# A change to a kernel

A Trainium2 kernel in Tile for eight cores. Each change is traced through the code before it is run; then its result is given, and at the end why.

## The inputs

From the reference program:

~~~python
kernel_name = 'mk_early_fusion_d1_tok_img1024_r4_a6e3a4'
~~~

The reference program's inputs, by name, type and shape, before any split over the cores:

~~~text
x: bfloat16 [32, 3, 96, 96]
txt: bfloat16 [32, 77, 256]
L0_tok_W: bfloat16 [256, 768]
L0_tok_b: bfloat16 [256]
L0_tok_cls_token: bfloat16 [1, 1, 256]
L0_tok_pos_enc: bfloat16 [1, 37, 256]
L0_attn_Wq: bfloat16 [256, 1024]
L0_attn_Wk: bfloat16 [256, 1024]
L0_attn_Wv: bfloat16 [256, 1024]
L0_attn_Wo: bfloat16 [1024, 256]
L0_ffn_router_w: bfloat16 [256, 8]
L0_ffn_router_b: bfloat16 [8]
L0_ffn_w1: bfloat16 [8, 256, 1024]
L0_ffn_b1: bfloat16 [8, 1024]
L0_ffn_w2: bfloat16 [8, 1024, 256]
L0_ffn_b2: bfloat16 [8, 256]
~~~

## The kernel

This version passes the check below.

~~~python
from concourse import mybir
import concourse.bass as bass
A = mybir.ActivationFunctionType
ALU = mybir.AluOpType
AX = mybir.AxisListType
BF = mybir.dt.bfloat16
F16 = mybir.dt.float16
F32 = mybir.dt.float32
S = 114
NB = 4
D = 256
NE = 8
CAP = 570
SL = 128
NEG = -1e30
SHIFT = 64
def input_shard_spec():
    return {}
def kernel(tc, ins, outs):
    nc = tc.nc
    out = outs[0]
    PS = bass.MemoryType.PSUM
    groups = [list(range(8))]
    with tc.tile_pool(name="wt", bufs=1) as wp, tc.tile_pool(name="work", bufs=2) as kp, tc.tile_pool(
        name="ps", bufs=2, space=PS
    ) as pp:
        def psum(shape, dt, tag, bufs):
            return pp.tile(shape, dt, tag=tag, name=tag, bufs=bufs)
        wtok = wp.tile([128, 2, 768], BF, name="wtok")
        nc.scalar.dma_start(out=wtok[:], in_=ins["L0_tok_W"].rearrange("(k p) f -> p k f", p=128))
        pid = nc.sync.partition_id()
        X = ins["x"].rearrange("b ch (nh p) w -> ch b p nh w", p=16)
        xs = wp.tile([48, NB, 6, 96], BF, name="xs")
        for j in range(NB):
            for ch in range(3):
                nc.sync.dma_start(
                    out=xs[ch * 16 : ch * 16 + 16, j],
                    in_=X[ch, bass.ds(pid + 8 * j, 1)].rearrange("o p n w -> (o p) n w"),
                )
        base = wp.tile([S, NB, D], BF, name="base")
        gpid = nc.gpsimd.partition_id()
        T = ins["txt"].rearrange("(j c) t d -> c t j d", c=8)
        nc.gpsimd.dma_start(
            out=base[37:S], in_=T[bass.ds(gpid, 1)].rearrange("o t j d -> (o t) j d")
        )
        pos = ins["L0_tok_pos_enc"].rearrange("o t d -> (o t) d")
        nc.scalar.dma_start(out=base[0:37], in_=pos.unsqueeze(1).to_broadcast([37, NB, D]))
        cb = wp.tile([2, D], BF, name="cb")
        nc.scalar.dma_start(out=cb[0:1], in_=ins["L0_tok_cls_token"].rearrange("a b d -> (a b) d"))
        nc.scalar.dma_start(out=cb[1:2], in_=ins["L0_tok_b"][:].unsqueeze(0))
        wqk = wp.tile([128, 2, 2, 1024], BF, name="wqk")
        wv = wp.tile([128, 2, 1024], BF, name="wv")
        wo = wp.tile([128, 8, D], BF, name="wo")
        nc.gpsimd.dma_start(out=wqk[:, 0], in_=ins["L0_attn_Wq"].rearrange("(k p) f -> p k f", p=128))
        nc.gpsimd.dma_start(out=wqk[:, 1], in_=ins["L0_attn_Wk"].rearrange("(k p) f -> p k f", p=128))
        nc.gpsimd.dma_start(out=wv[:], in_=ins["L0_attn_Wv"].rearrange("(k p) f -> p k f", p=128))
        nc.gpsimd.dma_start(out=wo[:], in_=ins["L0_attn_Wo"].rearrange("(k p) f -> p k f", p=128))
        rwb = wp.tile([128, 2, NE], BF, name="rwb")
        nc.gpsimd.dma_start(out=rwb[:], in_=ins["L0_ffn_router_w"].rearrange("(k p) e -> p k e", p=128))
        rbb = wp.tile([128, NE], BF, name="rbb")
        nc.gpsimd.dma_start(out=rbb[:], in_=ins["L0_ffn_router_b"][:].unsqueeze(0).to_broadcast([128, NE]))
        b1r = wp.tile([64, 128], BF, name="b1r")
        nc.gpsimd.dma_start(out=b1r[:], in_=ins["L0_ffn_b1"].rearrange("e (h p) -> (e h) p", p=128))
        b2r = wp.tile([1, NE, D], BF, name="b2r")
        nc.gpsimd.dma_start(out=b2r[:], in_=ins["L0_ffn_b2"][:].unsqueeze(0))
        w1 = wp.tile([128, NE, 2, 1024], BF, name="w1")
        w2 = wp.tile([128, NE, 8, D], BF, name="w2")
        for e in range(NE):
            nc.sync.dma_start(out=w1[:, e], in_=ins["L0_ffn_w1"][e].rearrange("(k p) h -> p k h", p=128))
            nc.sync.dma_start(out=w2[:, e], in_=ins["L0_ffn_w2"][e].rearrange("(h p) d -> p h d", p=128))
        idb = wp.tile([128, 128], BF, name="idb")
        nc.gpsimd.memset(idb[:], 1.0)
        nc.gpsimd.affine_select(out=idb[:], in_=idb[:], pattern=[[-1, 128]], compare_op=ALU.is_equal, fill=0.0, base=0, channel_multiplier=1)
        idh = wp.tile([128, 128], F16, name="idh")
        nc.vector.tensor_copy(idh[:], idb[:])
        idf = wp.tile([128, 128], F32, name="idf")
        nc.vector.tensor_copy(idf[:], idb[:])
        id4 = wp.tile([S, 4, S], BF, name="id4")
        nc.vector.tensor_copy(id4[:], idb[0:S, 0:S].unsqueeze(1).to_broadcast([S, 4, S]))
        ind = wp.tile([2, S], BF, name="ind")
        nc.gpsimd.memset(ind[:], 1.0)
        nc.gpsimd.affine_select(out=ind[:], in_=ind[:], pattern=[[-1, S]], compare_op=ALU.is_ge, fill=0.0, base=0, channel_multiplier=36)
        nc.gpsimd.affine_select(out=ind[:], in_=ind[:], pattern=[[1, S]], compare_op=ALU.is_ge, fill=0.0, base=0, channel_multiplier=-1)
        U = wp.tile([S, S], BF, name="U")
        nc.gpsimd.memset(U[:], 1.0)
        nc.gpsimd.affine_select(out=U[:], in_=U[:], pattern=[[1, S]], compare_op=ALU.is_ge, fill=0.0, base=0, channel_multiplier=-1)
        mT = wp.tile([S, S], BF, name="mT")
        nc.gpsimd.memset(mT[:], 0.0)
        nc.gpsimd.affine_select(out=mT[:], in_=mT[:], pattern=[[1, S]], compare_op=ALU.is_ge, fill=NEG, base=0, channel_multiplier=-1)
        blk = wp.tile([8, 8, S], BF, name="blk")
        nc.gpsimd.memset(blk[:], 1.0)
        nc.gpsimd.affine_select(out=blk[:], in_=blk[:], pattern=[[-1, 8], [0, S]], compare_op=ALU.is_equal, fill=0.0, base=0, channel_multiplier=1)
        ones = wp.tile([128, 128], BF, name="ones")
        nc.gpsimd.memset(ones[:], 1.0)
        epst = wp.tile([128, 1], F32, name="epst")
        nc.gpsimd.memset(epst[:], 1e-5)
        iot = wp.tile([S, SL, NE], F16, name="iot")
        nc.gpsimd.iota(iot[:], pattern=[[1, SL], [0, NE]], base=0, channel_multiplier=0, allow_small_or_imprecise_dtypes=True)
        tbl = wp.tile([128, 8, 8, 32], F32, name="tbl")
        nc.gpsimd.memset(tbl[:], 1.0)
        nc.gpsimd.affine_select(out=tbl[:], in_=tbl[:], pattern=[[1, 8], [-1, 8], [0, 32]], compare_op=ALU.is_gt, fill=0.0, base=0, channel_multiplier=0)
        sel = wp.tile([128, 8, 32], F32, name="sel")
        vpid = nc.vector.partition_id()
        nc.vector.tensor_copy(sel[:], tbl[:, bass.ds(vpid, 1)].rearrange("p o r e -> p (o r) e"))
        rwf = wp.tile([128, 2, NE], F32, name="rwf")
        nc.vector.tensor_copy(rwf[:], rwb[:])
        rbf = wp.tile([128, NE], F32, name="rbf")
        nc.vector.tensor_copy(rbf[:], rbb[:])
        b1T = wp.tile([128, 64], F32, name="b1T")
        pb = psum([128, 64], BF, "mm", 2)
        nc.tensor.transpose(pb[:], b1r[:], idb[0:64, 0:64])
        nc.vector.tensor_copy(b1T[:], pb[:])
        WT = wp.tile([112, 8, D], BF, name="WT")
        nc.vector.memset(WT[32:64], 0.0)
        for half in range(2):
            for q in range(4):
                pw = psum([48, 2, D], BF, "mm", 2)
                for i in range(2):
                    p2 = half * 8 + q * 2 + i
                    for db in range(2):
                        nc.tensor.transpose(
                            pw[:, i, db * 128 : db * 128 + 128],
                            wtok[:, db].rearrange("p (c e) -> p e c", e=16)[:, p2],
                            idb[:],
                        )
                nc.any.tensor_copy(WT[half * SHIFT : half * SHIFT + 48, q * 2 : q * 2 + 2], pw[:])
        xp = wp.tile([112, NB, 8, 37], BF, name="xp")
        nc.vector.memset(xp[:], 0.0)
        r1 = wp.tile([S, NB, D], F32, name="r1")
        xnT = wp.tile([128, 2, NB, S], F16, name="xnT")
        def ln_stats(src, name):
            st = kp.tile([S, 6], F32, name=name + "st")
            nc.vector.bn_stats(st[:], src)
            mv = kp.tile([S, 2], F32, name=name + "mv")
            nc.vector.bn_aggr(mv[:], st[:])
            rs = kp.tile([S, 1], F32, name=name + "rs")
            nc.scalar.activation(rs[:], mv[:, 1:2], A.Ln, bias=epst[0:S])
            nc.scalar.activation(rs[:], rs[:], A.Exp, scale=-0.5)
            return mv, rs
        for b in range(NB):
            for half in range(2):
                nc.vector.tensor_copy(
                    xp[half * SHIFT : half * SHIFT + 48, b, :, 1:37].rearrange("p e (h w) -> p h w e", h=6),
                    xs[:, b].rearrange("p h (w e) -> p h w e", e=16)[:, :, :, half * 8 : half * 8 + 8],
                )
            ph = psum([S, D], F32, "sc", 2)
            nc.tensor.matmul(ph[:], lhsT=idb[0:S, 0:S], rhs=base[:, b], start=True, stop=False)
            for q in range(8):
                nc.tensor.matmul(ph[0:37], lhsT=xp[:, b, q], rhs=WT[:, q], start=False, stop=False)
            nc.tensor.matmul(ph[:], lhsT=ind[:], rhs=cb[:], start=False, stop=True)
            mv, rs = ln_stats(ph[:], "l1")
            xn = kp.tile([S, D], F16, name="xn")
            nc.vector.tensor_scalar(out=xn[:], in0=ph[:], scalar1=mv[:, 0:1], scalar2=rs[:], op0=ALU.subtract, op1=ALU.mult)
            rp = kp.tile([S, 1], F32, name="rp")
            nc.vector.tensor_scalar(out=rp[:], in0=rs[:], scalar1=1.0, scalar2=None, op0=ALU.add)
            nm = kp.tile([S, 1], F32, name="nm")
            nc.vector.scalar_tensor_tensor(out=nm[:], in0=mv[:, 0:1], scalar=-1.0, in1=rs[:], op0=ALU.mult, op1=ALU.mult)
            nc.scalar.activation(r1[:, b], ph[:], A.Identity, bias=nm[:], scale=rp[:])
            pt = psum([128, 2, S], F16, "ot", 1)
            for k in range(2):
                nc.tensor.transpose(pt[:, k], xn[:, k * 128 : k * 128 + 128], idh[0:S, 0:S])
            nc.vector.tensor_copy(xnT[:, :, b], pt[:])
        v = wp.tile([S, NB, 16, 65], F16, name="v")
        nc.gpsimd.memset(v[:, :, :, 64:65], 1.0)
        for b in range(NB):
            for n in range(2):
                pv = psum([S, 8, 64], F32, "mm", 2)
                for k in range(2):
                    nc.tensor.matmul(pv[:], lhsT=xnT[:, k, b], rhs=wv[:, k, n * 512 : n * 512 + 512], start=(k == 0), stop=(k == 1))
                nc.any.tensor_copy(v[:, b, n * 8 : n * 8 + 8, 0:64], pv[:])
        oT = wp.tile([128, 8, NB, S], F16, name="oT")
        for hp in range(8):
            qk = []
            for t in range(2):
                pq = psum([128, NB, S], F32, "mm", 2)
                for k in range(2):
                    nc.tensor.matmul(pq[:], lhsT=wqk[:, t, k, hp * 128 : hp * 128 + 128], rhs=xnT[:, k], start=(k == 0), stop=(k == 1))
                sb = kp.tile([128, NB, S], F16, name=f"qk{t}")
                nc.scalar.copy(sb[:], pq[:])
                qk.append(sb)
            sc = []
            nmx = kp.tile([S, 8], BF, name="nmx")
            for h in range(2):
                ps = psum([S, NB, S], F32, "sc", 2)
                nc.tensor.matmul(ps[:], lhsT=mT[:], rhs=id4[:], start=True, stop=True)
                for b in range(NB):
                    nc.tensor.matmul(ps[:, b], lhsT=qk[0][h * 64 : h * 64 + 64, b], rhs=qk[1][h * 64 : h * 64 + 64, b], start=False, stop=True, skip_group_check=True)
                nc.vector.tensor_reduce(out=nmx[:, h * 4 : h * 4 + 4], in_=ps[:], axis=AX.X, op=ALU.max, negate=True)
                sc.append(ps)
            pm = psum([8, S], BF, "ot", 1)
            nc.tensor.transpose(pm[:], nmx[:], idb[0:S, 0:S])
            nmT = kp.tile([8, S], BF, name="nmT")
            nc.vector.tensor_copy(nmT[:], pm[:])
            o = kp.tile([S, NB, 128], F16, name="o")
            for h in range(2):
                nc.tensor.matmul(sc[h][:], lhsT=nmT[:], rhs=blk[:, h * 4 : h * 4 + 4], start=False, stop=True, skip_group_check=True)
                pr = kp.tile([S, NB, S], F16, name="pr")
                nc.scalar.activation(pr[:], sc[h][:], A.Exp, scale=0.125)
                pt = psum([S, NB, S], F16, "pt", 1)
                for b in range(NB):
                    nc.tensor.transpose(pt[:, b], pr[:, b], idh[0:S, 0:S])
                prT = kp.tile([S, NB, S], F16, name="prT")
                nc.vector.tensor_copy(prT[:], pt[:])
                av = psum([S, NB, 65], F32, "av", 2)
                for b in range(NB):
                    nc.tensor.matmul(av[:, b], lhsT=prT[:, b], rhs=v[:, b, hp * 2 + h], start=True, stop=True)
                rc = kp.tile([S, NB], F32, name="rc")
                nc.vector.reciprocal(rc[:], av[:, :, 64])
                nc.vector.tensor_tensor(out=o[:, :, h * 64 : h * 64 + 64], in0=av[:, :, 0:64], in1=rc[:].unsqueeze(2).to_broadcast([S, NB, 64]), op=ALU.mult)
            po = psum([128, NB, S], F16, "ot", 1)
            for b in range(NB):
                nc.tensor.transpose(po[:, b], o[:, b], idh[0:S, 0:S])
            nc.any.tensor_copy(oT[:, hp], po[:])
        h1 = wp.tile([S, NB, D], F32, name="h1")
        z16 = wp.tile([S, NB, D], F16, name="z16")
        lg = wp.tile([S, NB, NE], F32, name="lg")
        m01 = wp.tile([S, NB, NE], BF, name="m01")
        gate = wp.tile([S, NB, NE], F32, name="gate")
        for b in range(NB):
            pw = psum([S, D], F32, "sc", 2)
            for hp in range(8):
                nc.tensor.matmul(pw[:], lhsT=oT[:, hp, b], rhs=wo[:, hp], start=(hp == 0), stop=(hp == 7))
            nc.vector.tensor_tensor(out=h1[:, b], in0=pw[:], in1=r1[:, b], op=ALU.add)
            mv, rs = ln_stats(h1[:, b], "l2")
            z = kp.tile([S, D], F32, name="z")
            nc.vector.tensor_scalar(out=z[:], in0=h1[:, b], scalar1=mv[:, 0:1], scalar2=rs[:], op0=ALU.subtract, op1=ALU.mult)
            nc.gpsimd.tensor_copy(z16[:, b], z[:])
            zt = psum([128, 2, S], F32, "av", 2)
            for k in range(2):
                nc.tensor.transpose(zt[:, k], z[:, k * 128 : k * 128 + 128], idf[0:S, 0:S])
            zT = kp.tile([128, 2, S], F32, name="zT")
            nc.vector.tensor_copy(zT[:], zt[:])
            pl = psum([S, NE], F32, "ot", 1)
            for k in range(2):
                nc.tensor.matmul(pl[:], lhsT=zT[:, k], rhs=rwf[:, k], start=(k == 0), stop=(k == 1))
            nc.vector.tensor_tensor(out=lg[:, b], in0=pl[:], in1=rbf[0:S], op=ALU.add)
            m8 = kp.tile([S, 8], F32, name="m8")
            nc.vector.max(m8[:], lg[:, b])
            nc.vector.tensor_scalar(out=m01[:, b], in0=lg[:, b], scalar1=m8[:, 1:2], scalar2=None, op0=ALU.is_ge)
            ng = kp.tile([S, 1], F32, name="ng")
            nc.vector.tensor_scalar(out=ng[:], in0=m8[:, 0:1], scalar1=-1.0, scalar2=None, op0=ALU.mult)
            sm = kp.tile([S, 1], F32, name="sm")
            nc.scalar.activation(gate[:, b], lg[:, b], A.Exp, bias=ng[:], accum_out=sm[:])
            nc.vector.reciprocal(sm[:], sm[:])
            nc.vector.tensor_scalar(out=gate[:, b], in0=gate[:, b], scalar1=sm[:], scalar2=None, op0=ALU.mult)
        pc = psum([128, 32], F32, "mm", 2)
        nc.tensor.matmul(pc[:], lhsT=ones[0:S], rhs=m01[:].rearrange("p b e -> p (b e)"), start=True, stop=True)
        mine = wp.tile([128, 32], F32, name="mine")
        nc.vector.tensor_copy(mine[:], pc[:])
        pi = psum([S, 32], F32, "mm", 2)
        nc.tensor.matmul(pi[:], lhsT=U[:], rhs=m01[:].rearrange("p b e -> p (b e)"), start=True, stop=True)
        incl = wp.tile([S, 32], F32, name="incl")
        nc.vector.tensor_copy(incl[:], pi[:])
        every = wp.tile([128, 8, 32], F32, name="every")
        with tc.collective(replica_groups=groups, shared_outs=[every[:]], sems=1) as cc:
            (recv,) = cc.sems
            cc.remote_dma_broadcast_einops(every[:], mine[:], remote_sem=recv, repeat="R p f -> S p R f")
            cc.wait_inc(recv, 16, acquire=[every[:]])
        g16 = wp.tile([S, NB, NE], F16, name="g16")
        nc.vector.tensor_copy(g16[:], gate[:])
        def t32(name):
            return wp.tile([128, NB, NE], F32, name=name)
        tot = t32("tot")
        nc.vector.tensor_reduce(out=tot[:].rearrange("p b e -> p (b e)"), in_=every[:].rearrange("p r f -> p f r"), axis=AX.X, op=ALU.add)
        evm = wp.tile([128, 8, 32], F32, name="evm")
        nc.vector.tensor_tensor(out=evm[:], in0=every[:], in1=sel[:], op=ALU.mult)
        off = t32("off")
        nc.vector.tensor_reduce(out=off[:].rearrange("p b e -> p (b e)"), in_=evm[:].rearrange("p r f -> p f r"), axis=AX.X, op=ALU.add)
        nc.vector.tensor_tensor(out=tot[:, 1], in0=tot[:, 0], in1=tot[:, 1], op=ALU.add)
        nc.vector.tensor_tensor(out=tot[:, 2], in0=tot[:, 1], in1=tot[:, 2], op=ALU.add)
        nc.vector.tensor_tensor(out=off[:, 1:4], in0=off[:, 1:4], in1=tot[:, 0:3], op=ALU.add)
        vc = t32("vc")
        nc.vector.tensor_scalar(out=off[:], in0=off[:], scalar1=-1.0, scalar2=float(CAP), op0=ALU.mult, op1=ALU.add)
        nc.vector.scalar_tensor_tensor(out=vc[:].rearrange("p b e -> p (b e)"), in0=off[:].rearrange("p b e -> p (b e)"), scalar=0.0, in1=mine[:], op0=ALU.max, op1=ALU.min)
        lo = t32("lo")
        nc.vector.memset(lo[:, 0], 0.0)
        nc.vector.tensor_copy(lo[:, 1], vc[:, 0])
        nc.vector.tensor_tensor(out=lo[:, 2], in0=vc[:, 0], in1=vc[:, 1], op=ALU.add)
        nc.vector.tensor_tensor(out=lo[:, 3], in0=lo[:, 2], in1=vc[:, 2], op=ALU.add)
        f = lambda t: t[0:S].rearrange("p b e -> p (b e)")
        vm = wp.tile([S, 32], F32, name="vm")
        nc.vector.tensor_tensor(out=vm[:], in0=incl[:], in1=f(vc), op=ALU.is_le)
        nc.vector.tensor_tensor(out=vm[:], in0=vm[:], in1=f(m01), op=ALU.mult)
        sl = wp.tile([S, 32], F32, name="sl")
        nc.vector.tensor_tensor(out=sl[:], in0=incl[:], in1=f(lo), op=ALU.add)
        nc.vector.tensor_tensor(out=sl[:], in0=sl[:], in1=vm[:], op=ALU.mult)
        sl16 = wp.tile([S, NB, NE], F16, name="sl16")
        nc.vector.tensor_scalar(out=f(sl16), in0=sl[:], scalar1=-1.0, scalar2=None, op0=ALU.add)
        Pm = wp.tile([S, NB, SL, NE], F16, name="Pm")
        for b in range(NB):
            nc.vector.tensor_tensor(out=Pm[:, b], in0=iot[:], in1=sl16[:, b].unsqueeze(1).to_broadcast([S, SL, NE]), op=ALU.is_equal)
        xd = wp.tile([128, 2, NE, SL], F16, name="xd")
        for k in range(2):
            for hf in range(2):
                pd = psum([128, 64, NE], F32, "mm", 2)
                for b in range(NB):
                    nc.tensor.matmul(pd[:], lhsT=z16[:, b, k * 128 : k * 128 + 128], rhs=Pm[:, b, hf * 64 : hf * 64 + 64], start=(b == 0), stop=(b == 3))
                nc.any.tensor_copy(xd[:, k, :, hf * 64 : hf * 64 + 64], pd[:].rearrange("p s e -> p e s"))
        pg = psum([128, NE], F32, "ot", 1)
        for e in range(NE):
            for b in range(NB):
                nc.tensor.matmul(pg[:, e : e + 1], lhsT=Pm[:, b, :, e], rhs=g16[:, b, e : e + 1], start=(b == 0), stop=(b == 3))
        gs = wp.tile([128, NE], F32, name="gs")
        nc.vector.tensor_copy(gs[:], pg[:])
        PT = wp.tile([128, NE, NB, S], F16, name="PT")
        for e in range(NE):
            pt = psum([128, NB, S], F16, "pt", 1)
            for b in range(NB):
                nc.tensor.transpose(pt[:, b], Pm[:, b, :, e], idh[0:S, 0:S])
            nc.vector.tensor_copy(PT[:, e], pt[:])
        y16 = wp.tile([128, NE, D], F16, name="y16")
        for e in range(NE):
            hT = kp.tile([128, 8, SL], F16, name="hT")
            for q in range(2):
                p1 = psum([128, 4, SL], F32, "mm", 2)
                for i in range(4):
                    hb = q * 4 + i
                    for k in range(2):
                        nc.tensor.matmul(p1[:, i], lhsT=w1[:, e, k, hb * 128 : hb * 128 + 128], rhs=xd[:, k, e], start=(k == 0), stop=(k == 1))
                    nc.scalar.activation(hT[:, hb], p1[:, i], A.Gelu, bias=b1T[:, e * 8 + hb : e * 8 + hb + 1])
            p2 = psum([128, D], F32, "sc", 2)
            for hb in range(8):
                nc.tensor.matmul(p2[:], lhsT=hT[:, hb], rhs=w2[:, e, hb], start=(hb == 0), stop=False)
            nc.tensor.matmul(p2[:], lhsT=ones[0:1], rhs=b2r[:, e], start=False, stop=True)
            nc.vector.tensor_scalar(out=y16[:, e], in0=p2[:], scalar1=gs[:, e : e + 1], scalar2=None, op0=ALU.mult)
        res = wp.tile([128, NB, D], BF, name="res")
        nc.gpsimd.memset(res[:], 0.0)
        for b in range(NB):
            py = psum([S, D], F32, "av", 2)
            for e in range(NE):
                nc.tensor.matmul(py[:], lhsT=PT[:, e, b], rhs=y16[:, e], start=(e == 0), stop=(e == 7))
            nc.vector.tensor_tensor(out=res[0:S, b], in0=py[:], in1=h1[:, b], op=ALU.add)
        allr = wp.tile([128, 8, NB, D], BF, name="allr")
        with tc.collective(replica_groups=groups, shared_outs=[allr[:]], sems=1) as cc:
            (recv,) = cc.sems
            cc.remote_dma_broadcast_einops(
                allr[:].rearrange("p r b d -> p r (b d)"), res[:].rearrange("p b d -> p (b d)"), remote_sem=recv, repeat="R p f -> S p R f"
            )
            cc.wait_inc(recv, 16, acquire=[allr[:]])
        for b in range(NB):
            nc.sync.dma_start(out=out[8 * b : 8 * b + 8].rearrange("r t d -> t r d"), in_=allr[0:S, :, b])
~~~

## The check

Each version is built for the chip and then run in the instruction-level simulator with its race detector on. The run must end, and the outputs must be finite and agree with the reference within bounds. A version can fail by a data race, a semaphore race, a deadlock, NaN or inf, wrong values, a read of memory that it has not written, or a refusal by the build. The simulator fills memory that was never written with NaN and refuses most reads of bytes that still belong to an earlier tile. Tile gives a tile its slot at its first write; tiles of one tag take their slots in the order in which the code first writes them, while other ready work may be reordered; a deadlock over slots is found when the kernel is built.

## Change 1, to the kernel above

~~~diff
--- before.py
+++ after.py
@@ -26,6 +26,9 @@
     ) as pp:
         def psum(shape, dt, tag, bufs):
             return pp.tile(shape, dt, tag=tag, name=tag, bufs=bufs)
+        idb = wp.tile([128, 128], BF, name="idb")
+        nc.gpsimd.memset(idb[:], 1.0)
+        nc.gpsimd.affine_select(out=idb[:], in_=idb[:], pattern=[[-1, 128]], compare_op=ALU.is_equal, fill=0.0, base=0, channel_multiplier=1)
         wtok = wp.tile([128, 2, 768], BF, name="wtok")
         nc.scalar.dma_start(out=wtok[:], in_=ins["L0_tok_W"].rearrange("(k p) f -> p k f", p=128))
         pid = nc.sync.partition_id()
@@ -40,9 +43,7 @@
         base = wp.tile([S, NB, D], BF, name="base")
         gpid = nc.gpsimd.partition_id()
         T = ins["txt"].rearrange("(j c) t d -> c t j d", c=8)
-        nc.gpsimd.dma_start(
-            out=base[37:S], in_=T[bass.ds(gpid, 1)].rearrange("o t j d -> (o t) j d")
-        )
+        nc.gpsimd.dma_start(out=base[37:S], in_=T[bass.ds(gpid, 1)].rearrange("o t j d -> (o t) j d"))
         pos = ins["L0_tok_pos_enc"].rearrange("o t d -> (o t) d")
         nc.scalar.dma_start(out=base[0:37], in_=pos.unsqueeze(1).to_broadcast([37, NB, D]))
         cb = wp.tile([2, D], BF, name="cb")
@@ -51,70 +52,50 @@
         wqk = wp.tile([128, 2, 2, 1024], BF, name="wqk")
         wv = wp.tile([128, 2, 1024], BF, name="wv")
         wo = wp.tile([128, 8, D], BF, name="wo")
-        nc.gpsimd.dma_start(out=wqk[:, 0], in_=ins["L0_attn_Wq"].rearrange("(k p) f -> p k f", p=128))
-        nc.gpsimd.dma_start(out=wqk[:, 1], in_=ins["L0_attn_Wk"].rearrange("(k p) f -> p k f", p=128))
-        nc.gpsimd.dma_start(out=wv[:], in_=ins["L0_attn_Wv"].rearrange("(k p) f -> p k f", p=128))
-        nc.gpsimd.dma_start(out=wo[:], in_=ins["L0_attn_Wo"].rearrange("(k p) f -> p k f", p=128))
+        nc.sync.dma_start(out=wqk[:, 0], in_=ins["L0_attn_Wq"].rearrange("(k p) f -> p k f", p=128))
+        nc.sync.dma_start(out=wqk[:, 1], in_=ins["L0_attn_Wk"].rearrange("(k p) f -> p k f", p=128))
+        nc.sync.dma_start(out=wv[:], in_=ins["L0_attn_Wv"].rearrange("(k p) f -> p k f", p=128))
+        nc.sync.dma_start(out=wo[:], in_=ins["L0_attn_Wo"].rearrange("(k p) f -> p k f", p=128))
         rwb = wp.tile([128, 2, NE], BF, name="rwb")
-        nc.gpsimd.dma_start(out=rwb[:], in_=ins["L0_ffn_router_w"].rearrange("(k p) e -> p k e", p=128))
+        nc.sync.dma_start(out=rwb[:], in_=ins["L0_ffn_router_w"].rearrange("(k p) e -> p k e", p=128))
         rbb = wp.tile([128, NE], BF, name="rbb")
-        nc.gpsimd.dma_start(out=rbb[:], in_=ins["L0_ffn_router_b"][:].unsqueeze(0).to_broadcast([128, NE]))
+        nc.sync.dma_start(out=rbb[:], in_=ins["L0_ffn_router_b"][:].unsqueeze(0).to_broadcast([128, NE]))
         b1r = wp.tile([64, 128], BF, name="b1r")
-        nc.gpsimd.dma_start(out=b1r[:], in_=ins["L0_ffn_b1"].rearrange("e (h p) -> (e h) p", p=128))
+        nc.sync.dma_start(out=b1r[:], in_=ins["L0_ffn_b1"].rearrange("e (h p) -> (e h) p", p=128))
         b2r = wp.tile([1, NE, D], BF, name="b2r")
-        nc.gpsimd.dma_start(out=b2r[:], in_=ins["L0_ffn_b2"][:].unsqueeze(0))
+        nc.sync.dma_start(out=b2r[:], in_=ins["L0_ffn_b2"][:].unsqueeze(0))
         w1 = wp.tile([128, NE, 2, 1024], BF, name="w1")
         w2 = wp.tile([128, NE, 8, D], BF, name="w2")
         for e in range(NE):
             nc.sync.dma_start(out=w1[:, e], in_=ins["L0_ffn_w1"][e].rearrange("(k p) h -> p k h", p=128))
             nc.sync.dma_start(out=w2[:, e], in_=ins["L0_ffn_w2"][e].rearrange("(h p) d -> p h d", p=128))
-        idb = wp.tile([128, 128], BF, name="idb")
-        nc.gpsimd.memset(idb[:], 1.0)
-        nc.gpsimd.affine_select(out=idb[:], in_=idb[:], pattern=[[-1, 128]], compare_op=ALU.is_equal, fill=0.0, base=0, channel_multiplier=1)
+        nc.scalar.preload_act_table_set("natural_log_exp_and_others")
+        warm = wp.tile([128, 512], BF, name="warm")
+        nc.vector.memset(warm[:], 0.0)
+        pwm = psum([128, 512], F32, "mm", 3)
+        for i in range(9):
+            nc.tensor.matmul(pwm[:], lhsT=warm[:, 0:128], rhs=warm[:], start=True, stop=True)
+        xp = wp.tile([112, NB, 8, 37], BF, name="xp")
+        WT = wp.tile([112, 8, D], BF, name="WT")
+        nc.gpsimd.memset(xp[32:64], 0.0)
+        nc.gpsimd.memset(xp[0:48, :, :, 0:1], 0.0)
+        nc.gpsimd.memset(xp[64:112, :, :, 0:1], 0.0)
+        nc.gpsimd.memset(WT[32:64], 0.0)
         idh = wp.tile([128, 128], F16, name="idh")
         nc.vector.tensor_copy(idh[:], idb[:])
         idf = wp.tile([128, 128], F32, name="idf")
         nc.vector.tensor_copy(idf[:], idb[:])
-        id4 = wp.tile([S, 4, S], BF, name="id4")
-        nc.vector.tensor_copy(id4[:], idb[0:S, 0:S].unsqueeze(1).to_broadcast([S, 4, S]))
         ind = wp.tile([2, S], BF, name="ind")
         nc.gpsimd.memset(ind[:], 1.0)
         nc.gpsimd.affine_select(out=ind[:], in_=ind[:], pattern=[[-1, S]], compare_op=ALU.is_ge, fill=0.0, base=0, channel_multiplier=36)
         nc.gpsimd.affine_select(out=ind[:], in_=ind[:], pattern=[[1, S]], compare_op=ALU.is_ge, fill=0.0, base=0, channel_multiplier=-1)
-        U = wp.tile([S, S], BF, name="U")
-        nc.gpsimd.memset(U[:], 1.0)
-        nc.gpsimd.affine_select(out=U[:], in_=U[:], pattern=[[1, S]], compare_op=ALU.is_ge, fill=0.0, base=0, channel_multiplier=-1)
-        mT = wp.tile([S, S], BF, name="mT")
-        nc.gpsimd.memset(mT[:], 0.0)
-        nc.gpsimd.affine_select(out=mT[:], in_=mT[:], pattern=[[1, S]], compare_op=ALU.is_ge, fill=NEG, base=0, channel_multiplier=-1)
-        blk = wp.tile([8, 8, S], BF, name="blk")
-        nc.gpsimd.memset(blk[:], 1.0)
-        nc.gpsimd.affine_select(out=blk[:], in_=blk[:], pattern=[[-1, 8], [0, S]], compare_op=ALU.is_equal, fill=0.0, base=0, channel_multiplier=1)
-        ones = wp.tile([128, 128], BF, name="ones")
-        nc.gpsimd.memset(ones[:], 1.0)
         epst = wp.tile([128, 1], F32, name="epst")
         nc.gpsimd.memset(epst[:], 1e-5)
-        iot = wp.tile([S, SL, NE], F16, name="iot")
-        nc.gpsimd.iota(iot[:], pattern=[[1, SL], [0, NE]], base=0, channel_multiplier=0, allow_small_or_imprecise_dtypes=True)
-        tbl = wp.tile([128, 8, 8, 32], F32, name="tbl")
-        nc.gpsimd.memset(tbl[:], 1.0)
-        nc.gpsimd.affine_select(out=tbl[:], in_=tbl[:], pattern=[[1, 8], [-1, 8], [0, 32]], compare_op=ALU.is_gt, fill=0.0, base=0, channel_multiplier=0)
-        sel = wp.tile([128, 8, 32], F32, name="sel")
-        vpid = nc.vector.partition_id()
-        nc.vector.tensor_copy(sel[:], tbl[:, bass.ds(vpid, 1)].rearrange("p o r e -> p (o r) e"))
-        rwf = wp.tile([128, 2, NE], F32, name="rwf")
-        nc.vector.tensor_copy(rwf[:], rwb[:])
-        rbf = wp.tile([128, NE], F32, name="rbf")
-        nc.vector.tensor_copy(rbf[:], rbb[:])
-        b1T = wp.tile([128, 64], F32, name="b1T")
-        pb = psum([128, 64], BF, "mm", 2)
-        nc.tensor.transpose(pb[:], b1r[:], idb[0:64, 0:64])
-        nc.vector.tensor_copy(b1T[:], pb[:])
-        WT = wp.tile([112, 8, D], BF, name="WT")
-        nc.vector.memset(WT[32:64], 0.0)
+        twot = wp.tile([128, 1], F32, name="twot")
+        nc.gpsimd.memset(twot[:], 2.0)
         for half in range(2):
             for q in range(4):
-                pw = psum([48, 2, D], BF, "mm", 2)
+                pw = psum([48, 2, D], BF, "mm", 3)
                 for i in range(2):
                     p2 = half * 8 + q * 2 + i
                     for db in range(2):
@@ -123,23 +104,30 @@
                             wtok[:, db].rearrange("p (c e) -> p e c", e=16)[:, p2],
                             idb[:],
                         )
-                nc.any.tensor_copy(WT[half * SHIFT : half * SHIFT + 48, q * 2 : q * 2 + 2], pw[:])
-        xp = wp.tile([112, NB, 8, 37], BF, name="xp")
-        nc.vector.memset(xp[:], 0.0)
+                [nc.vector.tensor_copy, nc.scalar.copy][q % 2](WT[half * SHIFT : half * SHIFT + 48, q * 2 : q * 2 + 2], pw[:])
         r1 = wp.tile([S, NB, D], F32, name="r1")
-        xnT = wp.tile([128, 2, NB, S], F16, name="xnT")
+        rhi = wp.tile([S, NB, D], F16, name="rhi")
+        rlo = wp.tile([S, NB, D], F16, name="rlo")
+        xnT = wp.tile([128, 2, NB, 128], F16, name="xnT")
+        oT = wp.tile([128, 8, NB, 128], F16, name="oT")
+        kT = [wp.tile([128, NB, 128], F16, name=f"kT{i}") for i in range(2)]
+        pr = [wp.tile([S, NB, 128], F16, name=f"pr{i}") for i in range(4)]
+        nc.gpsimd.memset(xnT[:, :, :, S:128], 0.0)
+        for t in kT + pr:
+            nc.gpsimd.memset(t[:, :, S:128], 0.0)
+        nc.gpsimd.memset(oT[:, :, :, S:128], 0.0)
         def ln_stats(src, name):
-            st = kp.tile([S, 6], F32, name=name + "st")
+            st = kp.tile([S, 6], F32, name=name + "st", bufs=4)
             nc.vector.bn_stats(st[:], src)
-            mv = kp.tile([S, 2], F32, name=name + "mv")
+            mv = kp.tile([S, 2], F32, name=name + "mv", bufs=4)
             nc.vector.bn_aggr(mv[:], st[:])
-            rs = kp.tile([S, 1], F32, name=name + "rs")
+            rs = kp.tile([S, 1], F32, name=name + "rs", bufs=4)
             nc.scalar.activation(rs[:], mv[:, 1:2], A.Ln, bias=epst[0:S])
             nc.scalar.activation(rs[:], rs[:], A.Exp, scale=-0.5)
             return mv, rs
         for b in range(NB):
             for half in range(2):
-                nc.vector.tensor_copy(
+                [nc.vector, nc.gpsimd][half].tensor_copy(
                     xp[half * SHIFT : half * SHIFT + 48, b, :, 1:37].rearrange("p e (h w) -> p h w e", h=6),
                     xs[:, b].rearrange("p h (w e) -> p h w e", e=16)[:, :, :, half * 8 : half * 8 + 8],
                 )
@@ -151,113 +139,142 @@
             mv, rs = ln_stats(ph[:], "l1")
             xn = kp.tile([S, D], F16, name="xn")
             nc.vector.tensor_scalar(out=xn[:], in0=ph[:], scalar1=mv[:, 0:1], scalar2=rs[:], op0=ALU.subtract, op1=ALU.mult)
+            pt = psum([128, 2, S], F16, "ot", 1)
+            for k in range(2):
+                nc.tensor.transpose(pt[:, k], xn[:, k * 128 : k * 128 + 128], idh[0:S, 0:S])
+            nc.vector.tensor_copy(xnT[:, :, b, 0:S], pt[:])
             rp = kp.tile([S, 1], F32, name="rp")
-            nc.vector.tensor_scalar(out=rp[:], in0=rs[:], scalar1=1.0, scalar2=None, op0=ALU.add)
+            nc.gpsimd.tensor_scalar(out=rp[:], in0=rs[:], scalar1=1.0, scalar2=None, op0=ALU.add)
             nm = kp.tile([S, 1], F32, name="nm")
-            nc.vector.scalar_tensor_tensor(out=nm[:], in0=mv[:, 0:1], scalar=-1.0, in1=rs[:], op0=ALU.mult, op1=ALU.mult)
+            nc.gpsimd.tensor_tensor(out=nm[:], in0=mv[:, 0:1], in1=rs[:], op=ALU.mult)
+            nc.gpsimd.tensor_scalar(out=nm[:], in0=nm[:], scalar1=-1.0, scalar2=None, op0=ALU.mult)
             nc.scalar.activation(r1[:, b], ph[:], A.Identity, bias=nm[:], scale=rp[:])
-            pt = psum([128, 2, S], F16, "ot", 1)
-            for k in range(2):
-                nc.tensor.transpose(pt[:, k], xn[:, k * 128 : k * 128 + 128], idh[0:S, 0:S])
-            nc.vector.tensor_copy(xnT[:, :, b], pt[:])
+            nc.gpsimd.tensor_copy(rhi[:, b], r1[:, b])
+            nc.gpsimd.tensor_tensor(out=rlo[:, b], in0=r1[:, b], in1=rhi[:, b], op=ALU.subtract)
+        U = wp.tile([S, S], BF, name="U")
+        nc.gpsimd.memset(U[:], 1.0)
+        nc.gpsimd.affine_select(out=U[:], in_=U[:], pattern=[[1, S]], compare_op=ALU.is_ge, fill=0.0, base=0, channel_multiplier=-1)
+        m4 = wp.tile([S, NB, S], BF, name="m4")
+        nc.gpsimd.memset(m4[:], 0.0)
+        nc.gpsimd.affine_select(out=m4[:], in_=m4[:], pattern=[[0, NB], [1, S]], compare_op=ALU.is_ge, fill=NEG, base=0, channel_multiplier=-1)
+        ones = wp.tile([128, 128], BF, name="ones")
+        nc.gpsimd.memset(ones[:], 1.0)
         v = wp.tile([S, NB, 16, 65], F16, name="v")
         nc.gpsimd.memset(v[:, :, :, 64:65], 1.0)
-        for b in range(NB):
-            for n in range(2):
-                pv = psum([S, 8, 64], F32, "mm", 2)
+        def v_proj(n):
+            for b in range(NB):
+                pv = psum([128, 8, 64], F32, "mm", 3)
                 for k in range(2):
                     nc.tensor.matmul(pv[:], lhsT=xnT[:, k, b], rhs=wv[:, k, n * 512 : n * 512 + 512], start=(k == 0), stop=(k == 1))
-                nc.any.tensor_copy(v[:, b, n * 8 : n * 8 + 8, 0:64], pv[:])
-        oT = wp.tile([128, 8, NB, S], F16, name="oT")
+                if b % 2:
+                    nc.scalar.copy(v[:, b, n * 8 : n * 8 + 8, 0:64], pv[0:S])
+                else:
+                    nc.vector.tensor_copy(v[:, b, n * 8 : n * 8 + 8, 0:64], pv[0:S])
         for hp in range(8):
-            qk = []
-            for t in range(2):
-                pq = psum([128, NB, S], F32, "mm", 2)
-                for k in range(2):
-                    nc.tensor.matmul(pq[:], lhsT=wqk[:, t, k, hp * 128 : hp * 128 + 128], rhs=xnT[:, k], start=(k == 0), stop=(k == 1))
-                sb = kp.tile([128, NB, S], F16, name=f"qk{t}")
-                nc.scalar.copy(sb[:], pq[:])
-                qk.append(sb)
-            sc = []
-            nmx = kp.tile([S, 8], BF, name="nmx")
+            pq = psum([128, NB, S], F32, "mm", 3)
+            for k in range(2):
+                nc.tensor.matmul(pq[:], lhsT=wqk[:, 0, k, hp * 128 : hp * 128 + 128], rhs=xnT[:, k, :, 0:S], start=(k == 0), stop=(k == 1))
+            qT = kp.tile([128, NB, S], F16, name="qT")
+            nc.vector.tensor_copy(qT[:], pq[:])
+            pk = psum([128, NB, S], F32, "mm", 3)
+            for k in range(2):
+                nc.tensor.matmul(pk[:], lhsT=wqk[:, 1, k, hp * 128 : hp * 128 + 128], rhs=xnT[:, k, :, 0:S], start=(k == 0), stop=(k == 1))
+            kt = kT[hp % 2]
+            nc.scalar.copy(kt[:, :, 0:S], pk[:])
+            if hp in (0, 3):
+                v_proj(hp // 3)
+            sc = [psum([128, NB, S], F32, "sc", 2) for h in range(2)]
             for h in range(2):
-                ps = psum([S, NB, S], F32, "sc", 2)
-                nc.tensor.matmul(ps[:], lhsT=mT[:], rhs=id4[:], start=True, stop=True)
-                for b in range(NB):
-                    nc.tensor.matmul(ps[:, b], lhsT=qk[0][h * 64 : h * 64 + 64, b], rhs=qk[1][h * 64 : h * 64 + 64, b], start=False, stop=True, skip_group_check=True)
-                nc.vector.tensor_reduce(out=nmx[:, h * 4 : h * 4 + 4], in_=ps[:], axis=AX.X, op=ALU.max, negate=True)
-                sc.append(ps)
-            pm = psum([8, S], BF, "ot", 1)
-            nc.tensor.transpose(pm[:], nmx[:], idb[0:S, 0:S])
-            nmT = kp.tile([8, S], BF, name="nmT")
-            nc.vector.tensor_copy(nmT[:], pm[:])
+                nc.tensor.matmul(sc[h][:], lhsT=idb[0:S], rhs=m4[:], start=True, stop=True)
+            for b in range(NB):
+                for h in range(2):
+                    nc.tensor.matmul(sc[h][:, b], lhsT=kt[h * 64 : h * 64 + 64, b], rhs=qT[h * 64 : h * 64 + 64, b], start=False, stop=True, skip_group_check=True)
             o = kp.tile([S, NB, 128], F16, name="o")
             for h in range(2):
-                nc.tensor.matmul(sc[h][:], lhsT=nmT[:], rhs=blk[:, h * 4 : h * 4 + 4], start=False, stop=True, skip_group_check=True)
-                pr = kp.tile([S, NB, S], F16, name="pr")
-                nc.scalar.activation(pr[:], sc[h][:], A.Exp, scale=0.125)
-                pt = psum([S, NB, S], F16, "pt", 1)
+                p = pr[(hp * 2 + h) % 4]
+                nc.scalar.activation(p[:, :, 0:S], sc[h][0:S], A.Exp, scale=0.125, bias=twot[0:S])
+                av = psum([128, NB, 65], F32, "av", 2)
                 for b in range(NB):
-                    nc.tensor.transpose(pt[:, b], pr[:, b], idh[0:S, 0:S])
-                prT = kp.tile([S, NB, S], F16, name="prT")
-                nc.vector.tensor_copy(prT[:], pt[:])
-                av = psum([S, NB, 65], F32, "av", 2)
-                for b in range(NB):
-                    nc.tensor.matmul(av[:, b], lhsT=prT[:, b], rhs=v[:, b, hp * 2 + h], start=True, stop=True)
-                rc = kp.tile([S, NB], F32, name="rc")
-                nc.vector.reciprocal(rc[:], av[:, :, 64])
-                nc.vector.tensor_tensor(out=o[:, :, h * 64 : h * 64 + 64], in0=av[:, :, 0:64], in1=rc[:].unsqueeze(2).to_broadcast([S, NB, 64]), op=ALU.mult)
+                    nc.tensor.matmul(av[:, b], lhsT=p[:, b], rhs=v[:, b, hp * 2 + h], start=True, stop=True)
+                rc = kp.tile([S, NB], F32, name="rc", bufs=4)
+                nc.vector.reciprocal(rc[:], av[0:S, :, 64])
+                nc.vector.tensor_tensor(out=o[:, :, h * 64 : h * 64 + 64], in0=av[0:S, :, 0:64], in1=rc[:].unsqueeze(2).to_broadcast([S, NB, 64]), op=ALU.mult)
             po = psum([128, NB, S], F16, "ot", 1)
             for b in range(NB):
                 nc.tensor.transpose(po[:, b], o[:, b], idh[0:S, 0:S])
-            nc.any.tensor_copy(oT[:, hp], po[:])
+            nc.vector.tensor_copy(oT[:, hp, :, 0:S], po[:])
+        iot = wp.tile([S, SL, NE], F16, name="iot")
+        nc.gpsimd.iota(iot[:], pattern=[[1, SL], [0, NE]], base=0, channel_multiplier=0, allow_small_or_imprecise_dtypes=True)
+        tbl = wp.tile([128, 8, 8, 32], F32, name="tbl")
+        nc.gpsimd.memset(tbl[:], 1.0)
+        nc.gpsimd.affine_select(out=tbl[:], in_=tbl[:], pattern=[[1, 8], [-1, 8], [0, 32]], compare_op=ALU.is_gt, fill=0.0, base=0, channel_multiplier=0)
+        sel = wp.tile([128, 8, 32], F32, name="sel")
+        nc.gpsimd.tensor_copy(sel[:], tbl[:, bass.ds(gpid, 1)].rearrange("p o r e -> p (o r) e"))
+        rbf = wp.tile([128, NE], F32, name="rbf")
+        nc.gpsimd.tensor_copy(rbf[:], rbb[:])
+        pcm = psum([128, NE], F32, "ot", 1)
+        for k in range(2):
+            nc.tensor.matmul(pcm[:], lhsT=ones[:], rhs=rwb[:, k], start=(k == 0), stop=(k == 1))
+        rwf = wp.tile([128, 2, NE], F32, name="rwf")
+        cm = wp.tile([128, NE], F32, name="cm")
+        nc.scalar.mul(cm[:], pcm[:], -1.0 / 256)
+        for k in range(2):
+            nc.gpsimd.tensor_tensor(out=rwf[:, k], in0=rwb[:, k], in1=cm[:], op=ALU.add)
+        b1T = wp.tile([128, 64], F32, name="b1T")
+        pb = psum([128, 64], BF, "ot", 1)
+        nc.tensor.transpose(pb[:], b1r[:], idb[0:64, 0:64])
+        nc.scalar.copy(b1T[:], pb[:])
+        PT = wp.tile([128, NE, NB, 128], F16, name="PT")
+        nc.gpsimd.memset(PT[:, :, :, S:128], 0.0)
+        res = wp.tile([128, NB, D], BF, name="res")
+        nc.gpsimd.memset(res[96:128], 0.0)
         h1 = wp.tile([S, NB, D], F32, name="h1")
         z16 = wp.tile([S, NB, D], F16, name="z16")
         lg = wp.tile([S, NB, NE], F32, name="lg")
         m01 = wp.tile([S, NB, NE], BF, name="m01")
         gate = wp.tile([S, NB, NE], F32, name="gate")
-        for b in range(NB):
-            pw = psum([S, D], F32, "sc", 2)
+        g16 = wp.tile([S, NB, NE], F16, name="g16")
+        for b in range(NB):
+            pw = psum([128, D], F32, "sc", 2)
+            nc.tensor.matmul(pw[:], lhsT=idh[0:S], rhs=rhi[:, b], start=True, stop=False)
+            nc.tensor.matmul(pw[:], lhsT=idh[0:S], rhs=rlo[:, b], start=False, stop=False)
             for hp in range(8):
-                nc.tensor.matmul(pw[:], lhsT=oT[:, hp, b], rhs=wo[:, hp], start=(hp == 0), stop=(hp == 7))
-            nc.vector.tensor_tensor(out=h1[:, b], in0=pw[:], in1=r1[:, b], op=ALU.add)
-            mv, rs = ln_stats(h1[:, b], "l2")
-            z = kp.tile([S, D], F32, name="z")
-            nc.vector.tensor_scalar(out=z[:], in0=h1[:, b], scalar1=mv[:, 0:1], scalar2=rs[:], op0=ALU.subtract, op1=ALU.mult)
-            nc.gpsimd.tensor_copy(z16[:, b], z[:])
+                nc.tensor.matmul(pw[:], lhsT=oT[:, hp, b], rhs=wo[:, hp], start=False, stop=(hp == 7))
+            nc.scalar.copy(h1[:, b], pw[0:S])
+            mv, rs = ln_stats(pw[0:S], "l2")
             zt = psum([128, 2, S], F32, "av", 2)
             for k in range(2):
-                nc.tensor.transpose(zt[:, k], z[:, k * 128 : k * 128 + 128], idf[0:S, 0:S])
+                nc.tensor.transpose(zt[:, k], h1[:, b, k * 128 : k * 128 + 128], idf[0:S, 0:S])
             zT = kp.tile([128, 2, S], F32, name="zT")
             nc.vector.tensor_copy(zT[:], zt[:])
             pl = psum([S, NE], F32, "ot", 1)
             for k in range(2):
                 nc.tensor.matmul(pl[:], lhsT=zT[:, k], rhs=rwf[:, k], start=(k == 0), stop=(k == 1))
-            nc.vector.tensor_tensor(out=lg[:, b], in0=pl[:], in1=rbf[0:S], op=ALU.add)
-            m8 = kp.tile([S, 8], F32, name="m8")
+            nc.vector.scalar_tensor_tensor(out=lg[:, b], in0=pl[:], scalar=rs[:], in1=rbf[0:S], op0=ALU.mult, op1=ALU.add)
+            m8 = kp.tile([S, 8], F32, name="m8", bufs=4)
             nc.vector.max(m8[:], lg[:, b])
             nc.vector.tensor_scalar(out=m01[:, b], in0=lg[:, b], scalar1=m8[:, 1:2], scalar2=None, op0=ALU.is_ge)
+            nc.gpsimd.tensor_scalar(out=z16[:, b], in0=h1[:, b], scalar1=mv[:, 0:1], scalar2=rs[:], op0=ALU.subtract, op1=ALU.mult)
             ng = kp.tile([S, 1], F32, name="ng")
-            nc.vector.tensor_scalar(out=ng[:], in0=m8[:, 0:1], scalar1=-1.0, scalar2=None, op0=ALU.mult)
+            nc.gpsimd.tensor_scalar(out=ng[:], in0=m8[:, 0:1], scalar1=-1.0, scalar2=None, op0=ALU.mult)
             sm = kp.tile([S, 1], F32, name="sm")
             nc.scalar.activation(gate[:, b], lg[:, b], A.Exp, bias=ng[:], accum_out=sm[:])
             nc.vector.reciprocal(sm[:], sm[:])
-            nc.vector.tensor_scalar(out=gate[:, b], in0=gate[:, b], scalar1=sm[:], scalar2=None, op0=ALU.mult)
-        pc = psum([128, 32], F32, "mm", 2)
+            nc.gpsimd.tensor_scalar(out=g16[:, b], in0=gate[:, b], scalar1=sm[:], scalar2=None, op0=ALU.mult)
+        nc.scalar.preload_act_table(A.Gelu)
+        pc = psum([128, 32], F32, "mm", 3)
         nc.tensor.matmul(pc[:], lhsT=ones[0:S], rhs=m01[:].rearrange("p b e -> p (b e)"), start=True, stop=True)
         mine = wp.tile([128, 32], F32, name="mine")
         nc.vector.tensor_copy(mine[:], pc[:])
-        pi = psum([S, 32], F32, "mm", 2)
-        nc.tensor.matmul(pi[:], lhsT=U[:], rhs=m01[:].rearrange("p b e -> p (b e)"), start=True, stop=True)
-        incl = wp.tile([S, 32], F32, name="incl")
-        nc.vector.tensor_copy(incl[:], pi[:])
         every = wp.tile([128, 8, 32], F32, name="every")
         with tc.collective(replica_groups=groups, shared_outs=[every[:]], sems=1) as cc:
             (recv,) = cc.sems
             cc.remote_dma_broadcast_einops(every[:], mine[:], remote_sem=recv, repeat="R p f -> S p R f")
             cc.wait_inc(recv, 16, acquire=[every[:]])
-        g16 = wp.tile([S, NB, NE], F16, name="g16")
-        nc.vector.tensor_copy(g16[:], gate[:])
+        pi = psum([S, 32], F32, "mm", 3)
+        nc.tensor.matmul(pi[:], lhsT=U[:], rhs=m01[:].rearrange("p b e -> p (b e)"), start=True, stop=True)
+        incl = wp.tile([S, 32], F32, name="incl")
+        nc.vector.tensor_copy(incl[:], pi[:])
         def t32(name):
             return wp.tile([128, NB, NE], F32, name=name)
         tot = t32("tot")
@@ -292,50 +309,51 @@
         xd = wp.tile([128, 2, NE, SL], F16, name="xd")
         for k in range(2):
             for hf in range(2):
-                pd = psum([128, 64, NE], F32, "mm", 2)
+                pd = psum([128, 64, NE], F32, "mm", 3)
                 for b in range(NB):
                     nc.tensor.matmul(pd[:], lhsT=z16[:, b, k * 128 : k * 128 + 128], rhs=Pm[:, b, hf * 64 : hf * 64 + 64], start=(b == 0), stop=(b == 3))
-                nc.any.tensor_copy(xd[:, k, :, hf * 64 : hf * 64 + 64], pd[:].rearrange("p s e -> p e s"))
+                if hf:
+                    nc.scalar.copy(xd[:, k, :, hf * 64 : hf * 64 + 64], pd[:].rearrange("p s e -> p e s"))
+                else:
+                    nc.vector.tensor_copy(xd[:, k, :, hf * 64 : hf * 64 + 64], pd[:].rearrange("p s e -> p e s"))
         pg = psum([128, NE], F32, "ot", 1)
         for e in range(NE):
             for b in range(NB):
                 nc.tensor.matmul(pg[:, e : e + 1], lhsT=Pm[:, b, :, e], rhs=g16[:, b, e : e + 1], start=(b == 0), stop=(b == 3))
         gs = wp.tile([128, NE], F32, name="gs")
         nc.vector.tensor_copy(gs[:], pg[:])
-        PT = wp.tile([128, NE, NB, S], F16, name="PT")
         for e in range(NE):
-            pt = psum([128, NB, S], F16, "pt", 1)
+            pt = psum([128, NB, S], F16, "ot", 1)
             for b in range(NB):
                 nc.tensor.transpose(pt[:, b], Pm[:, b, :, e], idh[0:S, 0:S])
-            nc.vector.tensor_copy(PT[:, e], pt[:])
+            nc.vector.tensor_copy(PT[:, e, :, 0:S], pt[:])
         y16 = wp.tile([128, NE, D], F16, name="y16")
+        py = [psum([128, 2, D], F32, "av", 2) for i in range(2)]
         for e in range(NE):
-            hT = kp.tile([128, 8, SL], F16, name="hT")
+            hT = kp.tile([128, 8, SL], F16, name="hT", bufs=3)
             for q in range(2):
-                p1 = psum([128, 4, SL], F32, "mm", 2)
+                p1 = psum([128, 4, SL], F32, "mm", 3)
                 for i in range(4):
                     hb = q * 4 + i
                     for k in range(2):
                         nc.tensor.matmul(p1[:, i], lhsT=w1[:, e, k, hb * 128 : hb * 128 + 128], rhs=xd[:, k, e], start=(k == 0), stop=(k == 1))
+                for i in range(4):
+                    hb = q * 4 + i
                     nc.scalar.activation(hT[:, hb], p1[:, i], A.Gelu, bias=b1T[:, e * 8 + hb : e * 8 + hb + 1])
             p2 = psum([128, D], F32, "sc", 2)
             for hb in range(8):
                 nc.tensor.matmul(p2[:], lhsT=hT[:, hb], rhs=w2[:, e, hb], start=(hb == 0), stop=False)
             nc.tensor.matmul(p2[:], lhsT=ones[0:1], rhs=b2r[:, e], start=False, stop=True)
             nc.vector.tensor_scalar(out=y16[:, e], in0=p2[:], scalar1=gs[:, e : e + 1], scalar2=None, op0=ALU.mult)
-        res = wp.tile([128, NB, D], BF, name="res")
-        nc.gpsimd.memset(res[:], 0.0)
-        for b in range(NB):
-            py = psum([S, D], F32, "av", 2)
-            for e in range(NE):
-                nc.tensor.matmul(py[:], lhsT=PT[:, e, b], rhs=y16[:, e], start=(e == 0), stop=(e == 7))
-            nc.vector.tensor_tensor(out=res[0:S, b], in0=py[:], in1=h1[:, b], op=ALU.add)
-        allr = wp.tile([128, 8, NB, D], BF, name="allr")
-        with tc.collective(replica_groups=groups, shared_outs=[allr[:]], sems=1) as cc:
-            (recv,) = cc.sems
-            cc.remote_dma_broadcast_einops(
-                allr[:].rearrange("p r b d -> p r (b d)"), res[:].rearrange("p b d -> p (b d)"), remote_sem=recv, repeat="R p f -> S p R f"
-            )
-            cc.wait_inc(recv, 16, acquire=[allr[:]])
-        for b in range(NB):
-            nc.sync.dma_start(out=out[8 * b : 8 * b + 8].rearrange("r t d -> t r d"), in_=allr[0:S, :, b])
+            for b in range(NB):
+                nc.tensor.matmul(py[b // 2][:, b % 2], lhsT=PT[:, e, b], rhs=y16[:, e], start=(e == 0 and b % 2 == 0), stop=(e == 7), skip_group_check=True)
+        for b in range(NB):
+            nc.vector.tensor_tensor(out=res[0:S, b], in0=py[b // 2][0:S, b % 2], in1=h1[:, b], op=ALU.add)
+        allr = [wp.tile([128, 8, D], BF, name=f"allr{b}") for b in range(NB)]
+        with tc.collective(replica_groups=groups, shared_outs=[t[:] for t in allr], sems=NB) as cc:
+            for b in range(NB):
+                cc.remote_dma_broadcast_einops(allr[b][:], res[:, b], remote_sem=cc.sems[b], repeat="R p f -> S p R f")
+            for b in range(NB):
+                cc.wait_inc(cc.sems[b], 16, acquire=[allr[b][:]])
+        for b in range(NB):
+            nc.sync.dma_start(out=out[8 * b : 8 * b + 8].rearrange("r t d -> t r d"), in_=allr[b][0:S])
~~~

### Trace

**Step 1. The hunks in order.**
- `idb` moves to the top.
- The `txt` load is only reformatted.
- Eight weight and bias loads move from `nc.gpsimd` to `nc.sync`.
- New: a table preload, `warm` and `pwm`. `xp` and `WT` get partial memsets on gpsimd. `id4`, `mT` and `blk` go, and `U`, `ones`, `iot`, `tbl`, `sel` move down. `twot` is added.
- Tag "mm" goes to 3 buffers and "pt" disappears.
- New: `rhi`, `rlo`, `kT`; `pr` becomes four `wp` tiles. `xnT`, `oT` and `PT` are padded to 128.
- The l1 loop moves small operations to gpsimd.
- Attention computes transposed scores, with no maximum, mask `m4` and bias 2.
- The router uses centred `rwf`. The residual enters by matmul.
- `py` becomes two two-batch tiles accumulated over `e`, and `hT` has 3 buffers.
- `allr` becomes four tiles with four semaphores.

**Step 2. PSUM banks.** The tags are mm 3, sc 2, av 2, ot 1, which makes 8 banks of 8. Every "mm" call says 3. The largest tiles include `pwm` (512 fp32 = 2048 B), `p1` (4*128*4 = 2048 B) and `py` (2*256*4 = 2048 B). Each fits one bank.

**Step 3. Do the partial memsets leave unwritten bytes?** `xp[:, b, q]` is read on partitions 0 to 111 and columns 0 to 36. Column 0 is written on 0:48, 32:64 and 64:112. Columns 1:37 are written by copies on 0:48 and 64:112, and `xp[32:64]` fills 48:64. `WT` is covered by copies on 0:48 and 64:112 plus `WT[32:64]`. `res` is covered by 0:114 and 96:128. None is left open.

**Step 4. Padding.** `xnT[:, k, b]`, `kt[..., b]`, `p[:, b]`, `oT[:, hp, b]` and `PT[:, e, b]` are now 128 columns wide. Columns 114:128 of each are set by memsets ahead of their readers, and later copies write only 0:S. `idb[0:S]` and `idh[0:S]` are fully written. Readers of the wide outputs take `[0:S]`.

**Step 5. Are the transposed scores right?** `lhsT=kt`, `rhs=qT` gives out[key, query]. `m4` keeps 0 where query - key >= 0 and puts NEG elsewhere, which is causal. The mask matmul with `start=True` writes all 456 columns, so the later `start=False` matmuls add. `p[key, b, query]` as `lhsT` against `v` gives out[query, 65], and column 64 is the sum, so the factor e^2 cancels. fp16 overflows only when s/8 + 2 exceeds about 11.09. Inputs are normalised, but the weight scale is not printed, so this stays a small doubt.

**Step 6. Row tiles.** Heads use rows 0:64 and 64:128, now interleaved over h. h=0 always writes `sc[0]` and h=1 always writes `sc[1]`. The PSUM page of the Trainium skill forbids two row tiles writing one bank together. Here they hit different banks.

**Step 7. Head order of `v`.** `hp in (0, 3)` calls `v_proj(0)` and `v_proj(1)`. hp=0 needs heads 0 and 1; hp=3 needs 6 and 7, from n=0; hp=4 needs 8 and 9, from n=1, computed one trip before; hp=7 needs 14 and 15. All are written first.

**Step 8. Router algebra.** `pcm` is the sum of `rwb` over 256 rows, and `cm` is minus its mean. So h1 @ (rw - mean) = h1 @ rw - mu * sum(rw), and `scalar=rs[:]` scales it, with `rbf` added. This equals the old logits up to rounding. `rhi + rlo` keeps about 22 bits of `r1`. In `scalar_tensor_tensor` one tensor is in PSUM and the other in SBUF, which is legal.

**Step 9. gpsimd operands.** `rp`, `nm`, `rhi`, `rlo`, `z16`, `ng`, `g16`, `rwf` and `sel` touch SBUF only, and PSUM sources stay on vector or scalar. `sel` indexes with `gpid`, read on gpsimd, the engine that now uses it. The copy from xs 0:48 to xp 64:112 changes start partition; the Trainium skill does not say this is barred.

**Step 10. `py` accumulation.** e=0, b=0 has start True and clears the bank's bits. b=1 has start False and meets clear bits in disjoint columns, so it overwrites. b=2 and b=3 do the same in `py[1]`. At e=3 all add, and e=7 ends. b=0 and b=1 write one bank of one tile, so code order stands. Values hold.

**Step 11. Slots and collectives.** `sc[0]` and `sc[1]` are first written in code order, and `py` takes both "av" slots after the last `zt` and is not contested later. "ot" runs pt, po, pcm, pb, pl, pg, pt, each drained before the next. Each of four broadcasts has its own semaphore and destination with a matching wait of 16. No cycle appears.

**Step 12. Does SBUF still hold everything?** Per-partition bytes, rounded to 32, for `wp`:
- wtok 3072, xs 4608, base 2048, cb 512, wqk 8192, wv 4096, wo 4096, rwb 32, rbb 32, b1r 256, b2r 4096, w1 32768, w2 32768: 96576.
- idb 256, warm 1024, xp 2368, WT 4096, idh 256, idf 512, ind 256, epst and twot 64: 105408.
- r1 4096, rhi and rlo 4096, xnT 2048, oT 8192, kT 2048, pr 4096: 129984.
- U 256, m4 928, ones 256, v 8320, iot 2048, tbl 8192, sel 1024, rbf 32, rwf 64, cm 32, b1T 256: 151392.
- PT 8192, res 2048, h1 4096, z16 2048, lg, m01, gate and g16 384: 168160.
- mine 128, every 1024, incl 128, tot, off, vc and lo 512, evm 1024, vm and sl 256, sl16 64: 171296.
- Pm 8192, xd 4096, gs 32, y16 4096, allr 16384: 204096.

For `kp`: statistics 6*4*32 = 768, xn 1024, rp and nm 128, qT 1856, o 2048, rc 128, zT 1856, m8 128, ng and sm 128, hT 3*2048 = 6144: 14208.

The total is 218304.

**Step 13. Against the limit.** The SBUF page of the Trainium skill gives 224 KiB less 16 KiB of descriptor scratch, about 208 KiB = 212992 B. The new total is 5312 B above it. Does the same count admit the passing code? From `wp`, 14272 goes (warm, twot, rhi, rlo, kT, pr, cm, m4, the padding) and 3008 returns (id4 928, mT 256, blk 1824), giving 192832. The old `kp` is 384 + 1024 + 128 + 3712 + 64 + 512 + 1856 + 1856 + 2048 + 64 + 2048 + 1856 + 192 + 4096 = 19840. The sum is 212672, 320 B under the limit. The count agrees with the passing code and puts the new one over. Every `wp` tile has its own name and hence its own slot, so lifetimes do not shrink the sum.

**Step 14. Weighing.** The arithmetic of attention, router and output holds, and no slot cycle or unordered access appears. The fault found comes at allocation, ahead of any execution: `rhi`, `rlo`, `kT`, `pr`, `qT`, `warm`, `m4`, the padding and the third `hT` buffer outgrow what the removed tiles free. The remaining doubt is the exact size of the builder's reserve, given only as approximate. The likeliest result is a build refusal for lack of SBUF space.

Verdict before the run: the build refuses it (chance of passing: 35 in 100).

### Result

The version was refused by the build.

~~~text
ValueError: Not enough space for pool "work" with 13.875 kb per partition, max_allocated=0 in MemoryType.SB. There was 8.53125 kb per partition left
Pool allocated at kernel.py:29
~~~

## Trying a fix

Steps 12 and 13 found this. The message's 13.875 kb for pool "work" is the 14208 B counted for `kp`; the 8.53125 kb left is 8736 B beside `wp`, so 5472 B are missing. `tbl` is dead after `sel`, before `Pm` starts; both take 8192 B.

~~~diff
--- before.py
+++ after.py
@@ -206,5 +206,5 @@
         iot = wp.tile([S, SL, NE], F16, name="iot")
         nc.gpsimd.iota(iot[:], pattern=[[1, SL], [0, NE]], base=0, channel_multiplier=0, allow_small_or_imprecise_dtypes=True)
-        tbl = wp.tile([128, 8, 8, 32], F32, name="tbl")
+        tbl = wp.tile([128, 8, 8, 32], F32, name="tbl", tag="big")
         nc.gpsimd.memset(tbl[:], 1.0)
         nc.gpsimd.affine_select(out=tbl[:], in_=tbl[:], pattern=[[1, 8], [-1, 8], [0, 32]], compare_op=ALU.is_gt, fill=0.0, base=0, channel_multiplier=0)
@@ -304,5 +304,5 @@
         sl16 = wp.tile([S, NB, NE], F16, name="sl16")
         nc.vector.tensor_scalar(out=f(sl16), in0=sl[:], scalar1=-1.0, scalar2=None, op0=ALU.add)
-        Pm = wp.tile([S, NB, SL, NE], F16, name="Pm")
+        Pm = wp.tile([S, NB, SL, NE], F16, name="Pm", tag="big")
         for b in range(NB):
             nc.vector.tensor_tensor(out=Pm[:, b], in0=iot[:], in1=sl16[:, b].unsqueeze(1).to_broadcast([S, SL, NE]), op=ALU.is_equal)
~~~

One shared 8192 B slot raises the space for `work` from 8736 to 16928 B against 14208 B, a margin of 2720 B. `Pm` must now wait for the copy into `sel`, which waits for nothing that `Pm` produces, so no slot cycle arises. The allocation stopped the first run, so numeric range in the exponent without a maximum, the split residual and the partial memsets remain untested; they weigh more than the shared slot. Chance of passing: 79 in 100.

The patched version passed the check.

The run confirms that the shared slot brings both pools within the space; the patched version was not run on a chip. It cures the fault and keeps the whole change. No order is added: `Pm` already follows `sel` through `evm`, `off`, `vc`, `vm` and `sl16`. Sharing slots between `xs` and `y16`, and between `WT` and `xd`, would free 8192 B too, untested.

## Why change 1 failed

The rule is capacity: the slots of both pools are reserved together, and each `wp` tile that shares its tag with no other holds its own slot until the end. It follows from the tile shapes and from the space that the build reports. The sum for `wp` plus that space implies 212832 B per partition. The earlier kernel, at 212672 B, was protected by 160 B; the net growth of 5632 B is more than that.

On a chip. The build refuses this version, so no program exists and nothing reaches a chip.

The trace in hindsight. The trace's verdict was right, and steps 12 and 13 decided it: the sum for `kp` recounts exactly.

Step 13 is false in "5312 B above it": the message gives 14208 - 8736 = 5472 B. Its "320 B under the limit" is also false: against the implied 212832 B the earlier kernel has 160 B spare. Both errors come from taking the limit as a full 212992 B.

The doubt in step 14 about the builder's reserve is settled by the message: the space for the two pools is 160 B smaller than assumed. The fp16 range doubt of step 5 is settled for the simulator's inputs by the patched version, which keeps that code. No second fault showed.

To carry over. When a change adds persistent padded or split copies to a kernel whose SBUF is nearly full, sum every slot of both pools in bytes, one per tag and buffer. Calibrate the sum on the passing version, since the 208 KiB figure is approximate. Where two large tiles in one pool are never live together, give them one tag.
